# A change to a kernel

A Trainium2 kernel in raw Bass. Each change is traced through the code before it is run; then its result is given, and at the end why.

## The inputs

The reference program's inputs, by name, type and shape:

~~~text
x: float32 [32, 256, 256]
ctx_1024: float32 [32, 120, 256]
fside_BxSxS2_0: float32 [32, 256, 120]
mask_BxSxS2_ik1: int32 [32, 256, 120]
L0_attn_Wq: float32 [256, 1024]
L0_attn_Wk: float32 [256, 256]
L0_attn_Wv: float32 [256, 256]
L0_attn_Wo: float32 [1024, 256]
L0_attn_Wvg: float32 [256, 256]
L0_attn_bvg: float32 [256]
L0_attn_Wog: float32 [256, 1024]
L0_attn_bog: float32 [1024]
L0_attn_Wqi: float32 [256, 256]
L0_attn_Wki: float32 [256, 64]
L0_attn_Wwi: float32 [256, 4]
L0_attn_bi: float32 [4]
L0_xattn_wq_k: float32 [256, 256]
L0_xattn_wq_b: float32 [256]
L0_xattn_wk_k: float32 [256, 256]
L0_xattn_wk_b: float32 [256]
L0_xattn_wv_k: float32 [256, 256]
L0_xattn_wv_b: float32 [256]
L0_xattn_wo_k: float32 [256, 256]
L0_xattn_wo_b: float32 [256]
L0_ffn_gate_weight: float32 [8, 256]
L0_ffn_e_score_correction_bias: float32 [8]
L0_ffn_gate_proj: float32 [8, 128, 256]
L0_ffn_up_proj: float32 [8, 128, 256]
L0_ffn_down_proj: float32 [8, 256, 128]
~~~

## The kernel

This version passes the check below. Parts that the changes do not touch are left out, as marked.

~~~python
from contextlib import ExitStack
import numpy as np
import concourse.bass as bass
from concourse import mybir
F = mybir.dt.float32
R = mybir.dt.float32r
I32 = mybir.dt.int32
ALU = mybir.AluOpType
ACT = mybir.ActivationFunctionType
B, L, C = 32, 256, 256
P = 128
T = L // P
CT = C // P
H, G, D = 16, 4, 64
RG = H // G
# ... lines 16 to 39 left out
class Fills:
    def __init__(self, banks, full, free, names):
        self.banks, self.full, self.free = banks, full, free
        self.at = {name: (n % len(banks), n // len(banks)) for n, name in enumerate(names)}
# ... lines 44 to 52 left out
    def wait_drained(self, eng, name):
        b, n = self.at[name]
        eng.wait_ge(self.free[b], n + 1)
    def filled(self, ins, name):
        ins.then_inc(self.full[self.at[name][0]], 1)
    def drained(self, ins, name):
        ins.then_inc(self.free[self.at[name][0]], 1)
# ... lines 60 to 89 stand in the diff
            out += [("b_n", u + 1)]
        out += [("b_t", u, 0), ("b_t", u, 1)]
        if u % T == 1 and g < G:
            out += rounded(g)
        if u + AHEAD < units:
            out += logits(u + AHEAD) + [("b_e", u + AHEAD)]
        out += [("b_l", u, 0), ("b_l", u, 1)]
        if u >= 2:
# ... lines 98 to 113 stand in the diff
            return ctx.enter_context(nc.sbuf_tensor("s_" + name, shape, dt))
        sems = []
        def sem(name):
            sems.append(keep.enter_context(nc.semaphore("s_" + name)))
            return sems[-1]
# ... lines 119 to 128 left out
        xnt = {k: sb("xnt" + k, [P, CT, L], R) for k in "hl"}
# ... lines 130 to 136 left out
        xct = {k: sb("xct" + k, [P, CT, L], R) for k in "hl"}
        mb = sb("mb", [P, T, L])
        vg = sb("vg", [P, T, G * D])
        g1t = sb("g1t", [P, HT, L])
        t1, t2, rs = sb("t1", [P, T, ROT]), sb("t2", [P, T, ROT]), sb("rs", [P, T, ROT])
# ... lines 142 to 148 stand in the diff
        pr = sb("pr", [P, 2, RG, L])
        rsum, rinv = sb("rsum", [P, 2, RG]), sb("rinv", [P, 2, RG])
        pt = {k: sb("pt" + k, [P, 2, T, RG * P], R) for k in "hl"}
        on = sb("on", [P, 2, 2, P])
        ot = {k: sb("ot" + k, [P, HT, L], R) for k in "hl"}
# ... lines 154 to 156 left out
        full, free = [sem(f"full{i}") for i in range(8)], [sem(f"free{i}") for i in range(8)]
        s_own = {e: sem("own_" + e) for e in ("dve", "pool")}
        arrive, fetched = sem("arrive"), sem("fetched")
        guess, rstd_ready, xn_ready = sem("guess"), sem("rstd_ready"), sem("xn_ready")
        xnt_hi = sem("xnt_hi")
        ist_hi = sem("ist_hi")
        sig_ready, sig_used = sem("sig_ready"), sem("sig_used")
        wt_ready = sem("wt_ready")
        xct_ready, vg_ready = sem("xct_ready"), sem("vg_ready")
# ... lines 166 to 172 stand in the diff
        go, passed = sem("go"), sem("passed")
        const_in, split = sem("const_in"), sem("split")
        stage_in = [sem("stage_in0"), sem("stage_in1")]
        xin_in, xres_in, stored = sem("xin_in"), sem("xres_in"), sem("stored")
# ... lines 177 to 185 stand in the diff
                              "b_w1a"):
                    b.append(s)
            return (Fills(psb[0:5], full[0:5], free[0:5], b),
                    Fills(psb[5:8], full[5:8], free[5:8], a))
        def iterations(eng, body):
            def meet(n):
                eng.drain().then_inc(arrive, 1)
                eng.wait_ge(go, n)
                eng.sem_inc(passed, 1)
# ... lines 195 to 205 left out
        stage = [sm[:, :, :, :].rearrange("p a b c -> p (a b c)"),
                 pr[:, :, :, :].rearrange("p a b c -> p (a b c)")]
# ... lines 208 to 210 left out
        def _(sp):
            sp.dma_start(xin[:, :, :], x[0].rearrange("(t p) c -> p t c", p=P)).then_inc(xin_in, 16)
            for n, (o, m) in enumerate(chunks):
# ... lines 214 to 220 left out
                return t[bass.ds(b, 1)].rearrange("o (t p) c -> p (o t) c", p=P)
            def body(b, attend, prepare, fetch):
                it = b + 1
                if attend:
                    sp.dma_start(xres[:, :, :], rows(x, b)).then_inc(xres_in, 16)
# ... lines 226 to 241 stand in the diff
            PRIME = 1
            sp.sem_inc(stored, 16)
            body(-1, False, True, True)
            if batches > 2:
                with sp.Fori(0, batches - 2) as b:
# ... lines 247 to 252 left out
        def _(pool):
            own = [0]
            def link(ins):
                own[0] += 1
                ins.then_inc(s_own["pool"], 1)
                pool.wait_ge(s_own["pool"], own[0])
# ... lines 259 to 269 stand in the diff
                            link(nc.gpsimd.tensor_scalar(nt[:, :], nt[:, :], -0.5, 1.5, ALU.mult, ALU.add))
                            i = nc.gpsimd.tensor_tensor(rstd[:, :], rstd[:, :], nt[:, :], ALU.mult)
                            if n < 2:
                                link(i)
                            else:
                                i.then_inc(rstd_ready, 1)
                    elif kind == "a_ix":
# ... lines 277 to 286 left out
                    elif kind == "b_r":
                        g, t = a
                        n = g * T + t
                        q = rs[:, t, 0:RG * D].rearrange("p (h d) -> p h d", d=D)
                        qs = st[:, t, 0:RG * 2 * D].rearrange("p (h s d) -> p h s d", s=2, d=D)
                        k, ks = rs[:, t, RG * D:ROT], st[:, t, RG * 2 * D:ST].rearrange("p (s d) -> p s d", d=D)
                        pool.wait_ge(rounded, n + 1)
# ... lines 294 to 309 stand in the diff
                        pool.wait_ge(ot_hi, u + 1)
                        to = [ot[k][:, 2 * g:2 * g + 2, t * P:(t + 1) * P] for k in "hl"]
                        nc.gpsimd.tensor_tensor(to[1], on[:, u % 2, :, :], to[0].bitcast(F), ALU.subtract)\
                            .then_inc(ot_ready, 1)
            iterations(pool, body)
        @block.scalar
        def _(act):
            for n, (o, m) in enumerate(chunks):
                act.wait_ge(stage_in[n % 2], 16 * (n // 2 + 1))
                nc.scalar.activation(wh[:, o:o + m], stage[n % 2][:, 0:m], ACT.Copy).then_inc(w_hi, 1)
# ... lines 320 to 327 stand in the diff
                        if attend:
                            fb.wait_full(act, ("b_pj", 0, 1))
                            act.wait_ge(xct_ready, 2)
                        nc.scalar.activation(xnt["h"][:, :, :], fa.bank(s)[:, :].rearrange("p (c l) -> p c l", l=L),
                                             ACT.Copy).then_inc(xnt_hi, 1)
                    elif kind == "a_ix":
                        t, = a
                        fa.wait_full(act, s)
                        ps = fa.bank(s)
# ... lines 337 to 339 left out
                        nc.scalar.activation(ks[:, 0:3:2, :], ps[:, HI * D:HI * D + D].unsqueeze(1).broadcast_to([P, 2, D]),
                                             ACT.Copy)
                        nc.scalar.activation(wth[:, t, :], ps[:, HI * D + D:NIDX], ACT.Tanh, scale=0.5).then_inc(ist_hi, 1)
                    elif kind == "a_iqx":
                        j, = a
                        fa.wait_full(act, s)
                        fa.drained(nc.scalar.activation(iqt[:, 2 * j:2 * j + 2, :],
                                   fa.bank(s)[:, :].rearrange("p (h l) -> p h l", l=L), ACT.Copy), s)
                    elif kind == "a_ikx":
                        fa.wait_full(act, s)
                        fa.drained(nc.scalar.activation(ikt[:, :, :],
                                   fa.bank(s)[:, :].rearrange("p (h l) -> p h l", l=L), ACT.Copy), s)
                    elif kind == "a_si":
                        t, j = a
                        fa.wait_full(act, s)
                        if t:
                            act.wait_ge(sig_used, j + 1)
                        for i in range(2):
                            h = 2 * j + i
                            ins = nc.scalar.activation(sig[:, j, i, :], fa.bank(s)[:, i * L:(i + 1) * L], ACT.Tanh,
                                                       bias=half[:, K_BI + h:K_BI + h + 1], scale=0.5)
                        fa.drained(ins, s)
                    elif kind == "b_vg":
                        fb.wait_drained(act, s)
                        nc.scalar.activation(vg[:, :, :], vg[:, :, :], ACT.Tanh, scale=0.5).then_inc(vg_ready, 1)
                    elif kind == "b_cp":
                        nc.scalar.activation(xct["h"][:, :, :], xnt["h"][:, :, :].bitcast(F), ACT.Copy)\
                            .then_inc(xct_ready, 1)
                    elif kind == "b_og":
# ... lines 369 to 374 left out
                        fb.drained(ins, s)
                    elif kind == "b_r":
# ... lines 377 to 380 left out
                            fb.wait_full(act, ("b_qx", g - 1, RG // 2 - 1))
                        q = rs[:, t, 0:RG * D].rearrange("p (h d) -> p h d", d=D)
                        qs = st[:, t, 0:RG * 2 * D].rearrange("p (h s d) -> p h s d", s=2, d=D)
                        k, ks = rs[:, t, RG * D:ROT], st[:, t, RG * 2 * D:ST].rearrange("p (s d) -> p s d", d=D)
# ... lines 385 to 392 stand in the diff
                        fb.wait_full(act, s)
                        fb.drained(nc.scalar.activation(kt[:, g % 2, :, :],
                                   fb.bank(s)[:, :].rearrange("p (h l) -> p h l", l=L), ACT.Copy), s)
                    elif kind == "b_qx":
                        g, j = a
                        fb.wait_full(act, s)
                        fb.drained(nc.scalar.activation(qt[:, g % 2, 2 * j:2 * j + 2, :],
                                   fb.bank(s)[:, :].rearrange("p (h l) -> p h l", l=L), ACT.Copy), s)
                    elif kind == "b_e":
# ... lines 402 to 405 left out
                        for h in range(RG):
                            ins = nc.scalar.activation(pr[:, u % 2, h, :], sm[:, u % 2, h, :], ACT.Exp,
# ... lines 408 to 410 left out
                    elif kind == "b_t":
                        u, j = a
                        fb.wait_full(act, s)
                        if u >= 2:
                            fb.wait_full(act, ("b_o", u - 2))
                        nc.scalar.activation(pt["h"][:, u % 2, :, j * 2 * P:(j + 1) * 2 * P],
                                             fb.bank(s)[:, :].rearrange("p (k n) -> p k n", k=T), ACT.Copy)\
                            .then_inc(pt_hi, 1)
                    elif kind == "b_h":
# ... lines 420 to 422 left out
                        fb.wait_drained(act, ("b_o", u))
# ... lines 424 to 427 left out
        def _(dve):
# ... lines 429 to 433 left out
            for n, (o, m) in enumerate(chunks):
                dve.wait_ge(w_hi, n + 1)
                nc.vector.tensor_tensor(wl[:, o:o + m], stage[n % 2][:, 0:m], wh[:, o:o + m].bitcast(F),
                                        ALU.subtract).then_inc(split, 1)
            dve.wait_ge(const_in, 48)
            nc.vector.tensor_scalar(half[:, :], cst[:, :], 0.5, None, ALU.mult).then_inc(split, 1)
# ... lines 440 to 449 stand in the diff
                        for t in range(T):
                            i = nc.vector.bn_aggr(mv[:, t, :], stats[:, t, :])
                        link(i)
                        link(nc.vector.tensor_scalar(var[:, :], mv[:, :, 1], EPS, None, ALU.add))
                        link(nc.vector.tensor_scalar(nt[:, :].bitcast(I32), var[:, :].bitcast(I32), 1, None,
                                                     ALU.logical_shift_right))
# ... lines 456 to 462 stand in the diff
                    elif kind == "a_xt":
                        dve.wait_ge(xnt_hi, 1)
                        fa.drained(nc.vector.tensor_tensor(xnt["l"][:, :, :],
                                   fa.bank(s)[:, :].rearrange("p (c l) -> p c l", l=L),
                                   xnt["h"][:, :, :].bitcast(F), ALU.subtract), s)
                    elif kind == "a_ix":
                        t, = a
                        dve.wait_ge(ist_hi, t + 1)
                        ps = fa.bank(s)
                        hs = ist[:, t, 0:HI * 2 * D].rearrange("p (h s d) -> p h s d", s=2, d=D)
                        ks = ist[:, t, HI * 2 * D:ST].rearrange("p (s d) -> p s d", d=D)
                        nc.vector.tensor_tensor(hs[:, :, 1, :], ps[:, 0:HI * D].rearrange("p (h d) -> p h d", d=D),
# ... lines 475 to 485 stand in the diff
                            if h == 0:
                                ins = nc.vector.tensor_scalar(score[:, t, :], sig[:, j, i, :], wt, None, ALU.mult)
                            else:
                                ins = nc.vector.scalar_tensor_tensor(score[:, t, :], sig[:, j, i, :], wt,
                                                                     score[:, t, :], ALU.mult, ALU.add)
# ... lines 491 to 505 left out
                    elif kind == "b_cp":
                        nc.vector.tensor_copy(xct["l"][:, :, :], xnt["l"][:, :, :].bitcast(F)).then_inc(xct_ready, 1)
                    elif kind == "b_mk":
                        link(nc.vector.tensor_scalar(mb[:, :, :], score[:, :, :], TAKEN / 2, MASKED, ALU.is_ge, ALU.mult))
                    elif kind == "b_vg":
                        fb.wait_full(dve, s)
                        ins = nc.vector.tensor_tensor(vg[:, :, :], fb.bank(s)[:, :].rearrange("p (t n) -> p t n", t=T),
                                                      cst[:, K_BVG:K_BVG + G * D].unsqueeze(1).broadcast_to([P, T, G * D]),
                                                      ALU.add)
                        fb.drained(ins, s)
                    elif kind == "b_pj":
# ... lines 517 to 524 left out
                        nc.vector.tensor_tensor(t1[:, t, :].rearrange("p (h d) -> p h d", d=D),
                                                ps[:, 0:ROT].rearrange("p (h d) -> p h d", d=D),
                                                cs[:, t, 0, :].unsqueeze(1).broadcast_to([P, RG + 1, D]), ALU.mult)
                        nc.vector.tensor_tensor(o5, r5[:, :, ::-1, :],
                                                cs[:, t, 1, :].rearrange("p (s d) -> p s d", s=2).unsqueeze(1)
# ... lines 530 to 538 stand in the diff
                        t = u % T
                        fb.wait_full(dve, s)
                        if u >= 2 and j == 0:
                            dve.wait_ge(exp_done, u - 1)
                        for i in range(2):
# ... lines 544 to 547 left out
                        fb.drained(ins, s)
                        if j == 1:
                            fb.wait_drained(dve, s)
                            nc.vector.tensor_scalar(nm[:, u % 2, :], mx[:, u % 2, :], -SCALE, None, ALU.mult)\
                                .then_inc(nm_ready, 1)
                    elif kind == "b_n":
# ... lines 554 to 559 stand in the diff
                        to = [pt[k][:, u % 2, :, j * 2 * P:(j + 1) * 2 * P] for k in "hl"]
                        fb.drained(nc.vector.tensor_tensor(
                            to[1], fb.bank(("b_t", u, j))[:, :].rearrange("p (k n) -> p k n", k=T), to[0].bitcast(F),
                            ALU.subtract), ("b_t", u, j))
                    elif kind == "b_g":
                        u, = a
                        g, t = u // T, u % T
                        if u == 0:
                            for j in range(HT // 2):
                                fb.wait_drained(dve, ("b_og", j))
                        fb.wait_full(dve, ("b_o", u))
                        if u >= 2:
                            dve.wait_ge(ot_ready, u - 1)
                        o = fb.bank(("b_o", u))[:, :].rearrange("p (i v q) -> p i v q", v=2, q=P)
                        for v, part in enumerate((slice(0, D), slice(D, P))):
                            ins = nc.vector.scalar_tensor_tensor(
                                on[part, u % 2, :, :], g1t[part, 2 * g:2 * g + 2, t * P:(t + 1) * P], 1.0,
                                o[part, :, v, :], ALU.add, ALU.mult)
                            if v == 0:
                                ins.then_inc(on_ready, 1)
                        fb.drained(ins, ("b_o", u))
                    elif kind in ("b_w0", "b_w1b"):
                        t = int(kind == "b_w1b")
                        s = ("b_w1a",) if t else s
# ... lines 584 to 586 left out
                        fb.drained(nc.vector.scalar_tensor_tensor(x1b[:, t, :], fb.bank(s)[:, 0:C], 0.25, xres[:, t, :],
                                                                  ALU.mult, ALU.add), s)
            iterations(dve, body)
        @block.tensor
        def _(pe):
# ... lines 592 to 595 left out
            def project(out, lhs, rhs, tiles, start=True, stop=True):
                pairs = [(c, a, b) for c in (range(tiles) if isinstance(tiles, int) else tiles) for a, b in PRODUCTS]
                for n, (c, a, b) in enumerate(pairs):
                    ins = mm(out, lhs(a, c), rhs(b, c), start and n == 0, stop and n == len(pairs) - 1)
                return ins
# ... lines 601 to 608 stand in the diff
                        fa.wait_free(pe, s)
                        for c in range(CT):
                            for t in range(T):
                                o = c * L + t * P
                                ins = nc.tensor.transpose(fa.bank(s)[:, o:o + P], xn[:, t, c * P:(c + 1) * P], idn[:, :])
                        fa.filled(ins, s)
                    elif kind == "a_ix":
                        t, = a
                        fa.wait_drained(pe, ("a_xt",))
                        fa.wait_free(pe, s)
                        fa.filled(project(fa.bank(s)[:, 0:NIDX], lambda k, c: xnt[k][:, c, t * P:(t + 1) * P],
                                          weight(O_IDX, NIDX, 0, NIDX), CT), s)
                    elif kind == "a_iqx":
                        j, = a
                        for t in range(T):
                            fa.wait_drained(pe, ("a_ix", t))
                        fa.wait_free(pe, s)
                        for i in range(2):
                            for t in range(T):
                                o = i * L + t * P
                                h = 2 * j + i
                                ins = nc.tensor.transpose(fa.bank(s)[:, o:o + P],
                                                          ist[:, t, h * P:(h + 1) * P].bitcast(F), idn[:, :])
                        fa.filled(ins, s)
                    elif kind == "a_ikx":
                        fa.wait_free(pe, s)
                        for i in range(2):
                            for t in range(T):
                                o, f = i * L + t * P, HI * 2 * D + i * D
                                ins = nc.tensor.transpose(fa.bank(s)[:, o:o + P], ist[:, t, f:f + P].bitcast(F), idn[:, :])
                        fa.filled(ins, s)
                    elif kind == "a_si":
                        t, j = a
                        fa.wait_drained(pe, ("a_ikx",))
                        fa.wait_drained(pe, ("a_iqx", j))
                        fa.wait_free(pe, s)
                        for i in range(2):
                            for k in range(2):
                                ins = mm(fa.bank(s)[:, i * L:(i + 1) * L], iqt[:, 2 * j + i, t * P:(t + 1) * P],
                                         ikt[:, k, :], k == 0, k == 1)
                        fa.filled(ins, s)
                    elif kind == "b_vg":
                        for t in range(T):
                            ins = project(fb.bank(s)[:, t * L:(t + 1) * L], lambda k, c: xnt[k][:, c, t * P:(t + 1) * P],
                                          weight(O_VG, G * D, 0, G * D), CT)
                        fb.filled(ins, s)
                    elif kind == "b_og":
                        j, = a
                        fb.wait_free(pe, s)
                        for i in range(2):
                            ins = project(fb.bank(s)[:, i * L:(i + 1) * L], weight(O_OG, H * D, (2 * j + i) * P, P),
                                          lambda k, c: xnt[k][:, c, :], CT)
                        fb.filled(ins, s)
                    elif kind == "b_pj":
                        g, t = a
                        src = xct if g else xnt
                        if g:
                            pe.wait_ge(xct_ready, 2)
                        fb.wait_free(pe, s)
                        fb.filled(project(fb.bank(s)[:, 0:NPJ], lambda k, c: src[k][:, c, t * P:(t + 1) * P],
# ... lines 669 to 687 left out
                    elif kind == "b_s":
# ... lines 689 to 692 left out
                        fb.wait_free(pe, s)
                        for i in range(2):
                            for k in range(2):
                                ins = mm(fb.bank(s)[:, i * L:(i + 1) * L], qt[:, g % 2, 2 * j + i, t * P:(t + 1) * P],
                                         kt[:, g % 2, k, :], k == 0, k == 1)
# ... lines 698 to 704 stand in the diff
                                o = k * 2 * P + i * P
                                ins = nc.tensor.transpose(fb.bank(s)[:, o:o + P],
                                                          pr[:, u % 2, 2 * j + i, k * P:(k + 1) * P], idn[:, :])
                        fb.filled(ins, s)
                    elif kind == "b_o":
# ... lines 710 to 713 left out
                        pe.wait_ge(va_ready, T * (g + 1))
                        fb.wait_free(pe, s)
                        fb.filled(project(fb.bank(s)[:, :], lambda m, k: va[m][:, k, g, :, :].rearrange("p a d -> p (a d)"),
                                          lambda m, k: pt[m][:, u % 2, k, :], T), s)
                    elif kind == "b_w0":
# ... lines 719 to 721 left out
                    elif kind == "b_w1a":
# ... lines 723 to 726 left out
                    elif kind == "b_w1b":
                        pe.wait_ge(ot_ready, G * T)
                        fb.filled(project(fb.bank(("b_w1a",))[:, 0:C], lambda k, c: ot[k][:, c, P:2 * P],
                                          weight(O_WO, C, 0, C), range(HT - 2, HT), start=False), ("b_w1a",))
# ... lines 731 to 737 left out
E, I = 8, 128
# ... lines 739 to 786 left out
def cross_and_feed(nc, keep, x1, ctxt, gp, mask, out, w2, k2, ident, batches=B):
    with ExitStack() as ctx:
        def sb(name, shape, dt=F):
            return ctx.enter_context(nc.sbuf_tensor("x_" + name, shape, dt))
        sems = []
        def sem(name):
            sems.append(keep.enter_context(nc.semaphore("x_" + name)))
            return sems[-1]
# ... lines 795 to 807 left out
        xnt = {k: sb("xnt" + k, [P, CT, L], R) for k in "hl"}
# ... lines 809 to 835 left out
        full, free = [sem(f"full{i}") for i in range(8)], [sem(f"free{i}") for i in range(8)]
        s_own = {e: sem("own_" + e) for e in ("dve", "pool")}
        arrive, fetched = sem("arrive"), sem("fetched")
        guess, rstd_ready, xn_ready = sem("guess"), sem("rstd_ready"), sem("xn_ready")
        xin_read = sem("xin_read")
        ctt_hi, xnt_hi, ox_hi, x2t_hi = sem("ctt_hi"), sem("xnt_hi"), sem("ox_hi"), sem("x2t_hi")
        neg_ready, kf_ready, kbd_ready = sem("neg_ready"), sem("kf_ready"), sem("kbd_ready")
        qx_ready, nmx_ready, exp_done, pc_ready = sem("qx_ready"), sem("nmx_ready"), sem("exp_done"), sem("pc_ready")
        x2c_ready, sc_exp, cw_ready = sem("x2c_ready"), sem("sc_exp"), sem("cw_ready")
        sg_ready, hf_ready, hr_ready = sem("sg_ready"), sem("hf_ready"), sem("hr_ready")
        gp_here, xb_ready, last_add = sem("gp_here"), sem("xb_ready"), sem("last_add")
        xres_here = sem("xres_here")
        in_iteration = list(sems)
        go, passed = sem("go"), sem("passed")
        const_in, split, w_hi = sem("const_in"), sem("split"), sem("w_hi")
        stage_in = [sem("stage_in0"), sem("stage_in1")]
        xin_in, ctx_in, mi_in, gp_in, xres_in = (sem(n) for n in ("xin_in", "ctx_in", "mi_in", "gp_in", "xres_in"))
        stored, zeroed = sem("stored"), sem("zeroed")
        first, last = in_iteration[0].num, in_iteration[-1].num
        assert last - first == len(in_iteration) - 1
        def fills(feed, prepare):
            stages = cross_stages(feed, prepare)
            return (Fills(psb[0:4], full[0:4], free[0:4],
                          [s for s in stages if s[0] in ("f_gt", "f_gu", "f_cb", "f_dn")]),
                    Fills(psb[4:8], full[4:8], free[4:8],
                          [s for s in stages if s[0] in ("c_ct", "c_kv", "c_xt", "c_q", "c_l", "c_p", "c_o", "c_w", "c_x3")]))
        def iterations(eng, body):
            def meet(n):
                eng.drain().then_inc(arrive, 1)
                eng.wait_ge(go, n)
                eng.sem_inc(passed, 1)
# ... lines 867 to 881 left out
        def _(sp):
            def rows(t, b):
                return t[bass.ds(b, 1)].rearrange("o (t p) c -> p (o t) c", p=P)
            def fetch_next(b):
                sp.dma_start(xin[:, :, :], rows(x1, b)).then_inc(xin_in, 16)
# ... lines 887 to 889 left out
            for n, (o, m) in enumerate(chunks):
# ... lines 891 to 895 left out
            def body(b, feed, prepare, fetch):
                ff, fc = fills(feed, prepare)
# ... lines 898 to 900 left out
                if prepare:
                    sp.wait_ge(gp_in, (b + 2) * 16)
                    sp.sem_inc(gp_here, 1)
                    sp.wait_ge(xres_in, (b + 2) * 16)
                    sp.sem_inc(xres_here, 1)
                if prepare and fetch:
# ... lines 907 to 910 left out
                if feed:
                    sp.wait_ge(stored, (b + PRIME) * 16)
                    sp.sem_inc(last_add, 1)
# ... lines 914 to 916 left out
                if prepare and fetch:
                    for s in (xin_in, ctx_in, mi_in):
                        sp.wait_ge(s, (b + 3) * 16)
                        sp.sem_inc(fetched, 1)
                sp.wait_ge(arrive, 4)
                sp.sem_clear(range(first, last + 1))
                sp.sem_inc(go, 1)
            PRIME = 1
            sp.sem_inc(stored, 16)
# ... lines 926 to 934 left out
        def _(pool):
# ... lines 936 to 942 left out
            def newton(n_guess):
                pool.wait_ge(guess, n_guess)
                for n in range(3):
                    link(nc.gpsimd.tensor_tensor(nt[:, :], rstd[:, :], rstd[:, :], ALU.mult))
                    link(nc.gpsimd.tensor_tensor(nt[:, :], nt[:, :], var[:, :], ALU.mult))
                    link(nc.gpsimd.tensor_scalar(nt[:, :], nt[:, :], -0.5, 1.5, ALU.mult, ALU.add))
                    i = nc.gpsimd.tensor_tensor(rstd[:, :], rstd[:, :], nt[:, :], ALU.mult)
                    if n < 2:
                        link(i)
                    else:
                        i.then_inc(rstd_ready, 1)
            def body(b, feed, prepare, fetch):
                own[0] = 0
                ff, fc = fills(feed, prepare)
                for s in cross_stages(feed, prepare):
# ... lines 958 to 962 left out
                    elif kind == "c_kv":
# ... lines 964 to 966 left out
                        for c in range(CT):
                            for k in "hl":
                                ins = nc.gpsimd.tensor_tensor(
                                    kbd[k][:, c, :, :],
                                    kr[k][:, c, :].bitcast(F).unsqueeze(1).broadcast_to([P, HPT, LC]),
                                    cst[:, K_BD:K_BD + HPT].unsqueeze(2).broadcast_to([P, HPT, LC]), ALU.mult)
                        ins.then_inc(kbd_ready, 1)
                        pool.wait_ge(xres_here, 1)
                        nc.gpsimd.tensor_tensor(xb[:, :, :], xres[:, :, :],
                                                cst[:, K_XOB:K_XOB + C].unsqueeze(1).broadcast_to([P, T, C]),
# ... lines 977 to 995 left out
        def _(act):
            for n, (o, m) in enumerate(chunks):
# ... lines 998 to 1005 left out
            def body(b, feed, prepare, fetch):
                ff, fc = fills(feed, prepare)
                for s in cross_stages(feed, prepare):
# ... lines 1009 to 1011 left out
                    elif kind == "c_xt":
                        halves_hi(fc, s, xnt["h"], L, xnt_hi)
                    elif kind == "c_q":
# ... lines 1015 to 1018 left out
                        fc.drained(ins, s)
# ... lines 1020 to 1026 left out
                    elif kind == "c_p":
                        t, i = a
                        fc.wait_full(act, s)
                        fc.drained(nc.scalar.activation(ptc[0:LC, i * HC:(i + 1) * HC, t * P:(t + 1) * P],
# ... lines 1031 to 1037 left out
                    elif kind == "f_gt":
                        ff.wait_full(act, s)
                        ff.drained(nc.scalar.activation(sc[:, :, :], ff.bank(s)[:, 0:T * E].rearrange("p (t e) -> p t e", e=E),
# ... lines 1041 to 1049 left out
        def _(dve):
# ... lines 1051 to 1055 left out
            for n, (o, m) in enumerate(chunks):
# ... lines 1057 to 1060 left out
            nc.vector.tensor_scalar(qb4[:, :], cst[:, K_XQB:K_XQB + CT], XSCALE, None, ALU.mult).then_inc(split, 1)
            dve.wait_ge(split, len(chunks) + 1)
            dve.wait_ge(zeroed, 1)
            for s in (xin_in, ctx_in, mi_in):
                dve.wait_ge(s, 16)
            def norm_guess(src):
# ... lines 1067 to 1075 left out
                nc.vector.tensor_scalar(rstd[:, :].bitcast(I32), nt[:, :].bitcast(I32), -1.0, float(MAGIC),
                                        ALU.mult, ALU.add).then_inc(guess, 1)
            def normalise(src, n):
                dve.wait_ge(rstd_ready, n)
                for t in range(T):
                    ins = nc.vector.tensor_scalar(xn[:, t, :], src[:, t, :], mv[:, t, 0:1], rstd[:, t:t + 1],
                                                  ALU.subtract, ALU.mult)
# ... lines 1083 to 1085 left out
            def halves_lo(fl, s, to, width, sem_hi):
                dve.wait_ge(sem_hi, 1)
                fl.drained(nc.vector.tensor_tensor(
                    to["l"][:, :, :], fl.bank(s)[:, 0:CT * width].rearrange("p (c l) -> p c l", l=width),
                    to["h"][:, :, :].bitcast(F), ALU.subtract), s)
            def chosen(score, n, tri, top, out):
                rows = (P, T, n, n)
                own_, other = score.unsqueeze(3).broadcast_to(rows), score.unsqueeze(2).broadcast_to(rows)
# ... lines 1094 to 1099 left out
                for t in range(T):
                    ins = nc.vector.tensor_tensor(equal[:, t], equal[:, t], first, ALU.mult)
# ... lines 1102 to 1107 left out
            def body(b, feed, prepare, fetch):
                own[0] = 0
                ff, fc = fills(feed, prepare)
                for s in cross_stages(feed, prepare):
# ... lines 1112 to 1118 left out
                    elif kind == "c_xt":
                        halves_lo(fc, s, xnt, L, xnt_hi)
                    elif kind == "c_ng":
                        nc.vector.tensor_scalar(neg[:, :, :], mi[:, :, :], -1.0, NEG, ALU.add, ALU.mult)\
                            .then_inc(neg_ready, 1)
                    elif kind == "c_kv":
# ... lines 1125 to 1137 left out
                        fc.drained(ins, s)
                    elif kind == "c_l":
# ... lines 1140 to 1148 left out
                        fc.drained(ins, s)
                        if i == HX // HC - 1:
                            fc.wait_drained(dve, s)
                            nc.vector.tensor_scalar(nmx[:, t, :], mx[:, t, :], -1.0, None, ALU.mult).then_inc(nmx_ready, 1)
                    elif kind == "c_m":
# ... lines 1154 to 1158 left out
                        for h in range(HX):
                            ins = nc.vector.scalar_tensor_tensor(lm[:, t, h, :], lm[:, t, h, :], rs[:, t, h:h + 1],
                                                                 gpt[:, t, :], ALU.mult, ALU.mult)
# ... lines 1162 to 1165 left out
                    elif kind == "c_w":
# ... lines 1167 to 1170 left out
                        fc.drained(nc.vector.tensor_tensor(x2n[:, :, :], fc.bank(s)[:, :].rearrange("p (t n) -> p t n", t=T),
# ... lines 1172 to 1180 left out
                    elif kind == "f_rt":
# ... lines 1182 to 1184 left out
                        link(nc.vector.tensor_tensor(sfc[:, :, :], sc[:, :, :],
                                                     cst[:, K_ESB:K_ESB + E].unsqueeze(1).broadcast_to([P, T, E]), ALU.add))
# ... lines 1187 to 1189 left out
                        link(nc.vector.tensor_tensor(tmp[:, :, :].rearrange("p t (g k) -> p t g k", k=GSZ), pairs,
                                                     gm[:, :, :].unsqueeze(3).broadcast_to([P, T, NGRP, GSZ]), ALU.mult))
                        chosen(tmp[:, :, :], E, K_TRI, TOPK, cw[:, :, :])
                        link(nc.vector.tensor_tensor(cw[:, :, :], cw[:, :, :], sc[:, :, :], ALU.mult))
# ... lines 1194 to 1196 left out
                        nc.vector.tensor_tensor(cw[:, :, :], cw[:, :, :], wr[:, :].unsqueeze(2).broadcast_to([P, T, E]),
                                                ALU.mult).then_inc(cw_ready, 1)
                    elif kind == "f_gu":
# ... lines 1200 to 1206 left out
                        ff.drained(nc.vector.tensor_tensor(hu[:, e % 2, :], ff.bank(s)[:, L:2 * L], sg[:, e % 2, :],
                                                           ALU.mult), s)
                    elif kind == "f_h":
# ... lines 1210 to 1215 left out
                        ins = nc.vector.tensor_tensor(hf[:, e % 2, :], ff.bank(cb)[:, (e % 2) * L:(e % 2 + 1) * L],
                                                      hu[:, e % 2, :], ALU.mult)
                        if e % 2:
                            ff.drained(ins, cb)
                        else:
                            ins.then_inc(hf_ready, 1)
                    elif kind == "f_dn":
# ... lines 1223 to 1227 left out
                        ff.drained(nc.vector.tensor_tensor(ob[:, t, :], ff.bank(s)[:, 0:C], x2c[:, t, :], ALU.add), s)
            iterations(dve, body)
        @block.tensor
        def _(pe):
# ... lines 1232 to 1250 left out
            def body(b, feed, prepare, fetch):
                ff, fc = fills(feed, prepare)
                for s in cross_stages(feed, prepare):
# ... lines 1254 to 1271 left out
                    elif kind == "c_q":
                        fc.wait_drained(pe, ("c_xt",))
                        fc.wait_free(pe, s)
                        for f in range(CT):
                            ins = project(fc.bank(s)[:, f * L:(f + 1) * L], weight(O_XQ, C, f * P, P),
                                          lambda k, c: xnt[k][:, c, :], CT)
# ... lines 1278 to 1318 left out
                    elif kind == "f_gu":
                        e, = a
                        ff.wait_free(pe, s)
                        for n, o in enumerate((O_G, O_U)):
# ... lines 1323 to 1325 left out
                    elif kind == "f_cb":
# ... lines 1327 to 1329 left out
                        for j in range(2):
                            for t in range(T):
                                o, e = j * L + t * P, 2 * i + j
                                ins = nc.tensor.transpose(ff.bank(s)[:, o:o + P], cw[:, t, e:e + 1].broadcast_to([P, P]),
# ... lines 1334 to 1349 left out
def everywhere(v):
    return np.broadcast_to(v.reshape(1, -1), (P, v.size))
# ... lines 1352 to 1388 left out
~~~

## The check

Each version is built for the chip and then run in the instruction-level simulator with its race detector on. The run must end, and the outputs must be finite and agree with the reference within bounds. A version can fail by a data race, a semaphore race, a deadlock, NaN or inf, wrong values, a read of memory that it has not written, or a refusal by the build. The simulator fills memory that was never written with NaN and refuses most reads of bytes that still belong to an earlier tile.

## Change 1, to the kernel above

~~~diff
--- before.py
+++ after.py
@@ -60,30 +60,34 @@
 NTK = KSEL // 8
 NTA = 5
 AHEAD = 2
-def self_stages(attend, prepare):
+def self_stages(attend, prepare, fetch):
     units = G * T
+    norm = [("a_norm", 1)] if fetch else []
     ahead = []
     if prepare:
-        ahead = [[("a_norm",), ("a_xn",), ("a_xt",)], [("a_ix", 0), ("a_ix", 1)],
+        ahead = [[("a_xn",)], [("a_xt",)], [("a_ix", 0), ("a_ix", 1)],
                  [("a_iqx", 0), ("a_iqx", 1), ("a_ikx",)], [("a_si", 0, 0), ("a_si", 0, 1)],
                  [("a_si", 1, 0), ("a_si", 1, 1)]] + [[("a_tk", r)] for r in range(NTA)]
+        scores = {4: [("a_sc", 0, 0), ("a_sc", 0, 1)], 5: [("a_sc", 1, 0), ("a_sc", 1, 1)]}
     if not attend:
-        return [s for slot in ahead for s in slot]
+        return [("a_norm", 0)] + [s for n, slot in enumerate(ahead) for s in slot + scores.get(n, [])] + norm
     if not prepare:
-        ahead = [[], []]
+        ahead, scores = [[], [], []], {}
     def logits(u):
         return [("b_s", u, 0), ("b_s", u, 1)]
     def projected(g):
         return [("b_pj", g, 0), ("b_pj", g, 1)]
     def rounded(g):
         return [("b_r", g, 0), ("b_r", g, 1)]
+    def values(g):
+        return [("b_v", g, 0), ("b_v", g, 1)]
     def stacks(g):
         return [("b_kx", g), ("b_qx", g, 0), ("b_qx", g, 1)]
     late = [("b_tk", r) for r in range(NTA, NTK)]
-    out = [("b_vg",)] + projected(0) + [("b_cp",), ("b_og", 0)] + rounded(0) + late[:1]
-    out += ahead[0][:1] + [("b_og", 1), ("b_og", 2)] + late[1:2] + ahead[0][1:2] + [("b_og", 3)]
-    out += late[2:] + [("b_mk",)] + stacks(0) + ahead[0][2:] + logits(0) + [("b_e", 0)]
-    out += projected(1) + logits(1) + [("b_n", 0)] + rounded(1) + [("b_e", 1)] + ahead[1] + stacks(1)
+    out = ahead[0] + [("b_vg",)] + projected(0) + [("b_cp",), ("b_og", 0)] + rounded(0) + late[:1]
+    out += ahead[1] + [("b_og", 1), ("b_og", 2)] + late[1:2] + [("b_og", 3)]
+    out += late[2:] + [("b_mk",)] + stacks(0) + projected(1) + logits(0) + [("b_e", 0)]
+    out += rounded(1) + values(0) + logits(1) + ahead[2] + [("b_n", 0), ("b_e", 1)] + values(1) + stacks(1)
     for u in range(units):
         g = u // T + 2
         if u + 1 < units:
@@ -98,16 +102,24 @@
             out += [("b_h", u - 2)]
         if u >= 1:
             out += [("b_o", u - 1)]
-        if u + 2 < len(ahead):
-            out += ahead[u + 2]
+        if u == units - 1:
+            out += [("b_o", u)]
+        more = u + 3 < len(ahead) and u < units - 1
+        if more:
+            out += ahead[u + 3]
         if u >= 1:
             out += [("b_g", u - 1)]
         if u % T == 0 and g < G:
             out += projected(g)
+        if more:
+            out += scores.get(u + 3, [])
         if u % T == 1 and g < G:
-            out += stacks(g)
+            out += stacks(g) + values(g)
+        if u == units - 2:
+            out += norm
     u = units - 1
-    return out + [("b_h", u - 1), ("b_w1a",), ("b_o", u), ("b_g", u), ("b_h", u), ("b_w0",), ("b_w1b",)]
+    out += [("b_h", u - 1), ("b_g", u), ("b_h", u), ("b_w1a",), ("b_w0",), ("b_w1b",)]
+    return out + [s for slot in ahead[u + 3:] for s in slot]
 def self_attention(nc, keep, x, x1, w1, k1, rope, ident, batches=B):
     with ExitStack() as ctx:
         def sb(name, shape, dt=F):
@@ -142,7 +154,7 @@
         st = sb("st", [P, T, ST], R)
         kt = sb("kt", [P, 2, 2, L], R)
         qt = sb("qt", [P, 2, RG, L], R)
-        vf = sb("vf", [P, T, D])
+        vf = sb("vf", [P, 2, T, D])
         va = {k: sb("va" + k, [P, T, G, 2, D], R) for k in "hl"}
         sm = sb("sm", [P, 2, RG, L])
         mx, nm = sb("mx", [P, 2, RG]), sb("nm", [P, 2, RG])
@@ -166,7 +178,8 @@
         turned, summed, rounded, stacked = sem("turned"), sem("summed"), sem("rounded"), sem("stacked")
         va_hi, va_ready = sem("va_hi"), sem("va_ready")
         nm_ready, exp_done = sem("nm_ready"), sem("exp_done")
-        rinv_ready, pr_ready, pt_hi = sem("rinv_ready"), sem("pr_ready"), sem("pt_hi")
+        rinv_ready, pt_hi = sem("rinv_ready"), sem("pt_hi")
+        pr_ready = [sem("pr_ready0"), sem("pr_ready1")]
         on_ready, ot_hi, ot_ready = sem("on_ready"), sem("ot_hi"), sem("ot_ready")
         last_add = sem("last_add")
         in_iteration = list(sems)
@@ -177,9 +190,9 @@
         w_hi = sem("w_hi")
         first, last = in_iteration[0].num, in_iteration[-1].num
         assert last - first == len(in_iteration) - 1
-        def fills(attend, prepare):
+        def fills(attend, prepare, fetch):
             b, a = [], []
-            for s in self_stages(attend, prepare):
+            for s in self_stages(attend, prepare, fetch):
                 if s[0] in ("a_xt", "a_ix", "a_iqx", "a_ikx", "a_si"):
                     a.append(s)
                 elif s[0] in ("b_vg", "b_og", "b_pj", "b_kx", "b_qx", "b_s", "b_t", "b_o", "b_w0",
@@ -226,16 +239,16 @@
                 if prepare and fetch:
                     sp.wait_ge(xn_ready, T)
                     sp.dma_start(xin[:, :, :], rows(x, b + 2)).then_inc(xin_in, 16)
+                if prepare and fetch:
+                    sp.wait_ge(xin_in, (b + 3) * 16)
+                    sp.sem_inc(fetched, 1)
                 if attend:
                     sp.wait_ge(xres_in, (b + 1) * 16)
                     sp.wait_ge(stored, (b + PRIME) * 16)
                     sp.sem_inc(last_add, 1)
                     for s in (("b_w0",), ("b_w1a",)):
-                        fills(attend, prepare)[0].wait_drained(sp, s)
+                        fills(attend, prepare, fetch)[0].wait_drained(sp, s)
                     sp.dma_start(rows(x1, b), x1b[:, :, :]).then_inc(stored, 16)
-                if prepare and fetch:
-                    sp.wait_ge(xin_in, (b + 3) * 16)
-                    sp.sem_inc(fetched, 1)
                 sp.wait_ge(arrive, 4)
                 sp.sem_clear(range(first, last + 1))
                 sp.sem_inc(go, 1)
@@ -259,11 +272,11 @@
             pool.wait_ge(const_in, 48)
             def body(b, attend, prepare, fetch):
                 own[0] = 0
-                fb, fa = fills(attend, prepare)
-                for s in self_stages(attend, prepare):
+                fb, fa = fills(attend, prepare, fetch)
+                for s in self_stages(attend, prepare, fetch):
                     kind, a = s[0], s[1:]
                     if kind == "a_norm":
-                        pool.wait_ge(guess, 1)
+                        pool.wait_ge(guess, 1 + (not attend and a[0]))
                         for n in range(3):
                             link(nc.gpsimd.tensor_tensor(nt[:, :], rstd[:, :], rstd[:, :], ALU.mult))
                             link(nc.gpsimd.tensor_tensor(nt[:, :], nt[:, :], var[:, :], ALU.mult))
@@ -294,16 +307,18 @@
                         nc.gpsimd.tensor_tensor(qs[:, :, 1, :], q, qs[:, :, 0, :].bitcast(F), ALU.subtract)
                         nc.gpsimd.tensor_tensor(ks[:, 1, :], k, ks[:, 0, :].bitcast(F), ALU.subtract)\
                             .then_inc(stacked, 1)
+                    elif kind == "b_v":
+                        g, t = a
+                        n = g * T + t
                         pool.wait_ge(va_hi, n + 1)
-                        nc.gpsimd.tensor_tensor(va["l"][:, t, g, :, :], vf[:, t, :].unsqueeze(1).broadcast_to([P, 2, D]),
+                        nc.gpsimd.tensor_tensor(va["l"][:, t, g, :, :], vf[:, g % 2, t, :].unsqueeze(1).broadcast_to([P, 2, D]),
                                                 va["h"][:, t, g, :, :].bitcast(F), ALU.subtract).then_inc(va_ready, 1)
                     elif kind == "b_n":
                         u, = a
                         pool.wait_ge(rinv_ready, u + 1)
-                        for j in range(2):
-                            two = pr[:, u % 2, 2 * j:2 * j + 2, :]
-                            nc.gpsimd.tensor_tensor(two, two, rinv[:, u % 2, 2 * j:2 * j + 2].unsqueeze(2)
-                                                    .broadcast_to([P, 2, L]), ALU.mult).then_inc(pr_ready, 1)
+                        two = pr[:, u % 2, 2:4, :]
+                        nc.gpsimd.tensor_tensor(two, two, rinv[:, u % 2, 2:4].unsqueeze(2).broadcast_to([P, 2, L]),
+                                                ALU.mult).then_inc(pr_ready[1], 1)
                     elif kind == "b_h":
                         u, = a
                         g, t = u // T, u % T
@@ -320,8 +335,8 @@
             act.wait_ge(const_in, 48)
             act.wait_ge(split, len(chunks) + 1)
             def body(b, attend, prepare, fetch):
-                fb, fa = fills(attend, prepare)
-                for s in self_stages(attend, prepare):
+                fb, fa = fills(attend, prepare, fetch)
+                for s in self_stages(attend, prepare, fetch):
                     kind, a = s[0], s[1:]
                     if kind == "a_xt":
                         fa.wait_full(act, s)
@@ -385,8 +400,10 @@
                         nc.scalar.activation(qs[:, :, 0, :], q, ACT.Copy)
                         nc.scalar.activation(ks[:, 0:3:2, :], k.unsqueeze(1).broadcast_to([P, 2, D]), ACT.Copy)\
                             .then_inc(rounded, 1)
+                    elif kind == "b_v":
+                        g, t = a
                         fb.wait_drained(act, ("b_pj", g, t))
-                        nc.scalar.activation(va["h"][:, t, g, :, :], vf[:, t, :].unsqueeze(1).broadcast_to([P, 2, D]),
+                        nc.scalar.activation(va["h"][:, t, g, :, :], vf[:, g % 2, t, :].unsqueeze(1).broadcast_to([P, 2, D]),
                                              ACT.Copy).then_inc(va_hi, 1)
                     elif kind == "b_kx":
                         g, = a
@@ -440,10 +457,12 @@
             dve.wait_ge(xin_in, 16)
             def body(b, attend, prepare, fetch):
                 own[0] = 0
-                fb, fa = fills(attend, prepare)
-                for s in self_stages(attend, prepare):
+                fb, fa = fills(attend, prepare, fetch)
+                for s in self_stages(attend, prepare, fetch):
                     kind, a = s[0], s[1:]
                     if kind == "a_norm":
+                        if a[0]:
+                            dve.wait_ge(fetched, 1)
                         for t in range(T):
                             i = nc.vector.bn_stats(stats[:, t, :], xin[:, t, :])
                         link(i)
@@ -456,7 +475,8 @@
                         nc.vector.tensor_scalar(rstd[:, :].bitcast(I32), nt[:, :].bitcast(I32), -1.0, float(MAGIC),
                                                 ALU.mult, ALU.add).then_inc(guess, 1)
                     elif kind == "a_xn":
-                        dve.wait_ge(rstd_ready, 1)
+                        if not attend:
+                            dve.wait_ge(rstd_ready, 1)
                         for t in range(T):
                             nc.vector.tensor_scalar(xn[:, t, :], xin[:, t, :], mv[:, t, 0:1], rstd[:, t:t + 1],
                                                     ALU.subtract, ALU.mult).then_inc(xn_ready, 1)
@@ -475,11 +495,11 @@
                                                 hs[:, :, 0, :].bitcast(F), ALU.subtract)
                         fa.drained(nc.vector.tensor_tensor(ks[:, 1, :], ps[:, HI * D:HI * D + D],
                                                            ks[:, 0, :].bitcast(F), ALU.subtract), s)
-                    elif kind == "a_si":
+                    elif kind == "a_sc":
                         t, j = a
                         if j == 0:
                             dve.wait_ge(wt_ready, t + 1)
-                        fa.wait_drained(dve, s)
+                        fa.wait_drained(dve, ("a_si", t, j))
                         for i in range(2):
                             h = 2 * j + i
                             wt = wt1[:, t, h:h + 1]
@@ -530,9 +550,9 @@
                                                 .broadcast_to([P, RG + 1, 2, D // 2]), ALU.mult).then_inc(turned, 1)
                         if n == 0:
                             dve.wait_ge(vg_ready, 1)
-                        if g:
-                            dve.wait_ge(va_ready, n - 1)
-                        fb.drained(nc.vector.scalar_tensor_tensor(vf[:, t, :], vg[:, t, g * D:(g + 1) * D], 1.0,
+                        if g >= 2:
+                            dve.wait_ge(va_ready, n - 3)
+                        fb.drained(nc.vector.scalar_tensor_tensor(vf[:, g % 2, t, :], vg[:, t, g * D:(g + 1) * D], 1.0,
                                                                   ps[:, ROT:NPJ], ALU.add, ALU.mult), s)
                     elif kind == "b_s":
                         u, j = a
@@ -554,6 +574,11 @@
                         u, = a
                         dve.wait_ge(exp_done, u + 1)
                         nc.vector.reciprocal(rinv[:, u % 2, :], rsum[:, u % 2, :]).then_inc(rinv_ready, 1)
+                        dve.wait_ge(rinv_ready, u + 1)
+                        for h in range(2):
+                            ins = nc.vector.tensor_scalar(pr[:, u % 2, h, :], pr[:, u % 2, h, :],
+                                                          rinv[:, u % 2, h:h + 1], None, ALU.mult)
+                        ins.then_inc(pr_ready[0], 1)
                     elif kind == "b_l":
                         u, j = a
                         dve.wait_ge(pt_hi, 2 * u + j + 1)
@@ -601,8 +626,8 @@
             def weight(o, width, at, n):
                 return lambda k, c: w[k][:, o + c * width + at:o + c * width + at + n]
             def body(b, attend, prepare, fetch):
-                fb, fa = fills(attend, prepare)
-                for s in self_stages(attend, prepare):
+                fb, fa = fills(attend, prepare, fetch)
+                for s in self_stages(attend, prepare, fetch):
                     kind, a = s[0], s[1:]
                     if kind == "a_xt":
                         pe.wait_ge(xn_ready, T)
@@ -698,7 +723,7 @@
                         fb.filled(ins, s)
                     elif kind == "b_t":
                         u, j = a
-                        pe.wait_ge(pr_ready, 2 * u + j + 1)
+                        pe.wait_ge(pr_ready[j], u + 1)
                         fb.wait_free(pe, s)
                         for k in range(T):
                             for i in range(2):
~~~

### Trace

**Step 1, the hunks in order.**
- `self_stages`: gains `fetch`. `a_norm` gets an argument and moves to the tail of the previous iteration. `a_xn` and `a_xt` become slots 0 and 1. New stages `a_sc` and `b_v`. `b_o` of the last unit comes earlier and `b_w1a` later.
- `vf`: grows to `[P, 2, T, D]`, +512 bytes per partition.
- `pr_ready`: becomes two semaphores.
- `fills`: takes `fetch`.
- sp: the `fetched` block moves ahead of the `stored` wait.
- Pool: `guess` threshold; `b_v` split out of `b_r`; `b_n` keeps heads 2 and 3 only.
- Act: `b_v` split out of `b_r`.
- DVE: `a_norm` waits `fetched`; `a_xn` waits `rstd_ready` only without attend; `a_sc` replaces `a_si`; `vf` slot and `va_ready` threshold; `b_n` scales heads 0 and 1.
- PE: `b_t` waits `pr_ready[j]`.

**Step 2, the norm carried over an iteration.** Is `rstd` written before `a_xn` reads it? In the prologue (`attend` False, `fetch` True) the list starts with `("a_norm", 0)` and ends with `("a_norm", 1)`. Pool waits `1 + (not attend and a[0])`: 1 for the first, 2 for the second. With attend it is 1. DVE increments `guess` once per stage, so the counts agree even after the clear. In an attend iteration `a_xn` has no wait, but `mv` and `rstd` come from the previous iteration, and each engine does `eng.drain().then_inc(arrive, 1)` and waits `go`, which sp gives after `arrive` reaches 4. Iteration batches-2 has `fetch` False, prepares the last batch and uses the norm made one iteration earlier. The barrier closes this.

**Step 3, xin and fetched.** sp waits `xn_ready` T, loads `rows(x, b + 2)`, then waits `xin_in` at `(b + 3) * 16`: 32 for b = -1 (16 initial + 16), 48 for b = 0. Then `fetched` becomes 1, and DVE's `a_norm` with `a[0]` = 1 waits on it. Can sp's earlier wait form a cycle? `xn_ready` comes from `a_xn`, first in the attend list, which waits for nothing later. No cycle. In the prologue DVE has waited `rstd_ready` 1 before it rewrites `var`, `nt` and `rstd`, so Pool's reads are over.

**Step 4, the place of `a_xt`.** Which stages read the current batch's `xnt`? On PE: `b_vg` and `b_pj` with g = 0, and also `b_og`: `lambda k, c: xnt[k][:, c, :]`. The copy `xct` serves only `b_pj` with g > 0 (`src = xct if g else xnt`).

The old list was vg, pj 0, cp, og 0, r 0, tk, norm, og 1, og 2, tk, xn, og 3, tk, mk, kx/qx, and only then `a_xt` (`ahead[0][2:]`). The new list with attend and prepare is:

`a_xn, b_vg, b_pj 0 0, b_pj 0 1, b_cp, b_og 0, b_r 0 0, b_r 0 1, late, a_xt, b_og 1, b_og 2, late, b_og 3, ...`

because `out += ahead[1] + [("b_og", 1), ("b_og", 2)]` and `ahead[1]` is `[("a_xt",)]`. The next batch's transpose is now evacuated before three of the four gate projections.

**Step 5, what orders the writes against those reads?** Act's `a_xt` waits `fa.wait_full(act, s)`, `fb.wait_full(act, ("b_pj", 0, 1))` and `act.wait_ge(xct_ready, 2)`, then writes all of `xnt["h"]`. None of these names `b_og` 1, 2 or 3. DVE then writes `xnt["l"]` after `xnt_hi` 1.

On PE, the transposes of `a_xt` end with `fa.filled(ins, s)`, and the next PE stage is `b_og` 1. It has only `fb.wait_free(pe, s)`. Banks of the b list: vg 0, pj 0 0 in 1, pj 0 1 in 2, og 0 in 3, og 1 in 4. Bank 4 is at its first use in the iteration, so nothing of Act's later work is waited for. For og 2 (bank 0, after vg) and og 3 (bank 1, after pj 0 0) the wait concerns the drain by DVE of earlier stages, both ahead of its `a_xt`. So PE may read `xnt["h"]` for og 1 while Act writes it, in either order.

**Step 6, did Act's own order help before?** In the old list Act reached `a_xt` after its own `b_og` stages, which evacuate the four banks (some of those lines are left out), so the reads were complete by then. In the new list `b_og` 1 comes after `a_xt` on Act. That protection is gone and the diff adds no wait. If Act wins, g1t for these heads is made from batch b+1, so the values would be wrong as well. With batches at least 2 this occurs in the first attend iteration.

**Step 7, the split `b_v`.** DVE `b_pj` with g >= 2 waits `va_ready, n - 3`: n = 4 gives 1, which is unit (0, 0), the former user of `vf[:, 0, 0]`; n = 7 gives 4, unit (1, 1). Pool counts after waiting `va_hi`, so Act's read is covered too. `values(0)` and `values(1)` precede `projected(2)` in the list, and Pool waits nothing of group 2 first. Sound.

**Step 8, `b_n` and `b_t`.** DVE waits `exp_done`, then its own `rinv_ready` at u + 1, before reading `rinv` as a pointer scalar. The Trainium skill's VectorE page says such a same-engine read needs a semaphore, and one is there. The scalars are `[P, 1]` fp32 and legal. DVE writes heads 0 and 1, Pool heads 2 and 3: disjoint. PE waits `pr_ready[j]` at u + 1 and transposes heads 2j and 2j + 1. Matches.

**Step 9, scores and tail.** `a_sc` follows its `a_si` in every list. In the prologue si 1 on Act waits `sig_used` j + 1, which `a_sc 0 j` gives, and that waits only earlier drains. No cycle. In the tail `b_o 7` follows `b_o 6`, and `b_g 7` waits `ot_ready` 6, given by `b_h 5`, which is earlier. `b_w1a` and `b_w0` take adjacent banks, so the open accumulation of `b_w1a` is in a bank of its own.

**Step 10, forecast.** The prologue should run clean. The first attend iteration has Act's write of `xnt["h"]` in `a_xt` unordered with PE's reads in `b_og` 1 to 3, and likewise DVE's write of `xnt["l"]`. No printed line orders them, and bank rotation does not either. Wrong gate values may follow, but the race detector should meet the conflicting accesses first. Nothing else found fails earlier.

Verdict before the run: it fails with a data race (chance of passing: 4 in 100).

### Result

The version failed with a data race.

~~~text
RaceCondition: Single-core race (core 0)
WRITE(s_xnth) without proper synchronization with prior op READ(s_xnth) which is PE instruction #105, but this WRITE is only synchronized with PE instructions through #84.
Prior Instruction I-2436 :  PE Matmult out=[dt.float32@s_ps0_set+256:[[512, 128], [1, 256]]] in=[dt.float32r@s_xnth_set:[[512, 128], [1, 256]], dt.float32r@s_wl_set+4872:[[8328, 128], [1, 128]]] start_tensor_calc=False stop_tensor_calc=False tile_size=(128, 128) tile_position=(0, 0) 
Current Instruction I-606 : ACT Activation wait:S[s_xct_ready]>=2 out=[dt.float32r@s_xnth_set:[[512, 128], [1, 512]]] in=[dt.float32@s_ps5_set:[[512, 128], [1, 512]], 0, 1, 0] func=ActivationFunctionType.Copy  update:S[s_xnt_hi]++1
~~~

## Trying a fix

Steps 5 and 6 found this. PE #105, writing s_ps0 at 256, is the second half of `b_og` 2; Act's `a_xt` write is ordered only through #84. Act must wait for `b_og` 3, PE's last xnt reader, which preserves the moved stage.

~~~diff
--- before.py
+++ after.py
@@ -342,5 +342,5 @@
                         fa.wait_full(act, s)
                         if attend:
-                            fb.wait_full(act, ("b_pj", 0, 1))
+                            fb.wait_full(act, ("b_og", HT // 2 - 1))
                             act.wait_ge(xct_ready, 2)
                         nc.scalar.activation(xnt["h"][:, :, :], fa.bank(s)[:, :].rearrange("p (c l) -> p c l", l=L),
~~~

PE finishes matmuls in order, so the new wait covers `b_vg`, `b_pj` 0 and all `b_og` reads; DVE's write of `xnt["l"]` follows through `xnt_hi`. The new risk is a cycle, but `b_og` 1 to 3 take banks 4, 0 and 1, which need only drains of `b_vg` and `b_pj` 0 0, both ahead of `a_xt`. A hidden fault in left-out lines remains the larger risk. Chance of passing: 84 in 100.

The patched version passed the check.

The passing run confirms that the new wait removes the race without a deadlock in the simulator; the patched version was not run on a chip. It cures the fault: Act's write, and DVE's behind `xnt_hi`, now follow all gate reads. It gives up overlap of this evacuation with `b_og` 1 to 3. "Act must wait" is too strong: `b_og` could instead read the copy, `xct[k][:, c, :]`, after `xct_ready` 2.

## Why change 1 failed

A buffer may be overwritten only after its last reader of the old contents has finished, and a semaphore covers only the work ahead of its increment. Before the change, `a_xt` came after `b_og` 3 on PE. Matmuls complete in program order (the Trainium skill's TensorE page), so the fill of `a_xt` covered all gate reads.

A chip could be harmed (not run): the skill's architecture page calls unsynced access to the same memory by two engines a real hazard, and Act could overwrite operands still to be read.

The trace in hindsight. The trace's forecast was right. Steps 4 and 5 decided it. One clause is false, without effect on the verdict: step 9 says that `a_sc` waits only for earlier drains, but with j = 0 it also waits for `wt_ready` at t + 1, whose increment is on left-out lines. Step 6 is incomplete: it names only Act's evacuations, partly on left-out lines, and misses the printed protection, PE's order of `b_og` 3 before the `a_xt` fill. Step 2's flags for iteration batches-2 also rest on left-out lines. The first result shows Act's write of `xnt["h"]`; the matching DVE write of `xnt["l"]` is not in the message, but the patched version orders it too, through `xnt_hi`. The patched version, with the rest unchanged, also supports the closures of steps 2, 3 and 7 to 9 in the simulator.

To carry over. When a stage that refills a shared buffer is moved earlier in a common stage list, list every reader of the old contents, on any engine, and first those that now stand after it. Check that each is ordered before the overwrite, by a wait that names it or covers it, or that the reader uses a copy.
